# A change to a kernel

A Trainium2 kernel in raw Bass. Each change is traced through the code before it is run; then its result is given, and at the end why.

## The kernel

This version passes the check below.

~~~python
import concourse.bass as bass
from concourse import mybir
from contextlib import ExitStack
def xattn_ffn_program(
    nc: bass.Bass,
    x_tok: bass.AP,
    x_feat: bass.AP,
    ctx_kt: bass.AP,
    ids_kt: bass.AP,
    w_experts: bass.AP,
    w_ffn: bass.AP,
    out_feat: bass.AP,
):
    f32 = mybir.dt.float32
    f32r = mybir.dt.float32r
    i32 = mybir.dt.int32
    ALU = mybir.AluOpType
    ACT = mybir.ActivationFunctionType
    P = 128
    E = w_experts.shape[1]
    T = x_feat.shape[1]
    N = 512
    HALVES = T // N
    TPH = N // P
    STEPS = HALVES * E
    CH = w_experts.shape[2] // 2 // P
    M = STEPS * CH
    FC = w_ffn.shape[1] // 3 // P
    J = HALVES * FC
    LAG = 2
    SHARED = [0, 2 * HALVES - 1]
    BY_POOL = 2
    WARM = 16
    EPS = 1e-5
    SCALE = 1.0 / 127.0
    with ExitStack() as ctx:
        def sb(name, shape, dt=f32):
            return ctx.enter_context(nc.sbuf_tensor(name, shape, dt))
        def bank(name):
            return ctx.enter_context(nc.psum_tensor(name, [P, N], f32))
        def sem(name):
            return ctx.enter_context(nc.semaphore(name))
        xt = sb("xt", [P, T // P, P])
        acc = sb("acc", [P, T])
        cw = sb("cw", [P, T])
        ids = sb("ids", [P, T], i32)
        we = sb("we", [P, E, 2 * CH * P])
        wf = sb("wf", [P, 3 * FC * P], i32)
        ident = sb("ident", [P, P])
        ones = sb("ones", [P, P], f32r)
        neg_half = sb("neg_half", [P, TPH])
        warm = sb("warm", [P, 1])
        zero = sb("zero", [P, N], f32r)
        stats = sb("stats", [P, 2 * HALVES, TPH, 6])
        mv = sb("mv", [P, 2 * HALVES, TPH, 2])
        veps = sb("veps", [P, 2 * HALVES, TPH])
        rstd = sb("rstd", [P, 2 * HALVES, TPH])
        shift = sb("shift", [P, 2 * HALVES, TPH // 2])
        xn = sb("xn", [P, 2, TPH, P])
        nh = sb("nh", [P, 2 * HALVES, N], f32r)
        nl = sb("nl", [P, 2 * HALVES, N], f32r)
        weh = sb("weh", [P, E, 2 * CH * P], f32r)
        wel = sb("wel", [P, E, 2 * CH * P], f32r)
        wff = sb("wff", [P, 3 * FC * P])
        wfh = sb("wfh", [P, 3 * FC * P], f32r)
        wfl = sb("wfl", [P, 3 * FC * P], f32r)
        chl = sb("chl", [P, T], f32r)
        MR = 3
        msk = sb("msk", [P, MR, N], f32r)
        gbc = sb("gbc", [P, 2, N])
        gated = sb("gated", [P, 2, N])
        HR = 4
        hh = sb("hh", [P, HR, N], f32r)
        hl = sb("hl", [P, HR, N], f32r)
        sg = sb("sg", [P, 2, N])
        prod = sb("prod", [P, 2, N])
        fh = sb("fh", [P, J, N], f32r)
        fl = sb("fl", [P, J, N], f32r)
        res = sb("res", [P, T])
        hid = [bank(f"hid{i}") for i in range(HR)]
        outp = [bank(f"outp{i}") for i in range(2)]
        gate_ps = bank("gate_ps")
        tr_ps = bank("tr_ps")
        x0_in = [sem(f"x0_in{i}") for i in range(2)]
        x1_in = sem("x1_in")
        cw_in = [sem(f"cw_in{h}") for h in range(HALVES)]
        ids_in = [sem(f"ids_in{h}") for h in range(HALVES)]
        we_in = [sem(f"we_in{e}") for e in range(E)]
        wf_in = sem("wf_in")
        acc_in = sem("acc_in")
        zeroed = sem("zeroed")
        ident_ready = sem("ident_ready")
        consts_ready = sem("consts_ready")
        stats_ready = sem("stats_ready")
        aggr_ready = sem("aggr_ready")
        veps_ready = sem("veps_ready")
        rstd_ready = sem("rstd_ready")
        norm_ready = sem("norm_ready")
        y_turned = sem("y_turned")
        shift_ready = sem("shift_ready")
        norm_act_ready = sem("norm_act_ready")
        n_turned = sem("n_turned")
        nh_ready = sem("nh_ready")
        nl_ready = sem("nl_ready")
        w_hi = sem("w_hi")
        w_float = sem("w_float")
        w_lo = sem("w_lo")
        acc_last = sem("acc_last")
        zero_ready = sem("zero_ready")
        chi_ready = sem("chi_ready")
        chl_ready = sem("chl_ready")
        mask_ready = sem("mask_ready")
        gate_done = sem("gate_done")
        gbc_ready = sem("gbc_ready")
        hid_done = sem("hid_done")
        hh_ready = sem("hh_ready")
        hl_ready = sem("hl_ready")
        out_done = sem("out_done")
        gated_ready = sem("gated_ready")
        acc_done = sem("acc_done")
        up_done = sem("up_done")
        sg_ready = sem("sg_ready")
        prod_ready = sem("prod_ready")
        fh_ready = sem("fh_ready")
        fl_pool_ready = sem("fl_pool_ready")
        fl_ready = sem("fl_ready")
        down_done = sem("down_done")
        res_ready = sem("res_ready")
        stored = sem("stored")
        block = ctx.enter_context(nc.Block())
        def turned_tile(h, j):
            if h == HALVES - 1 and j >= TPH // 2:
                return gate_ps[:, (j - TPH // 2) * P:(j - TPH // 2 + 1) * P]
            return tr_ps[:, j * P:(j + 1) * P]
        def half(t, h):
            return t[:, h * N:(h + 1) * N]
        @block.sync
        def _(sp):
            def load_routing(h):
                sp.dma_start(half(cw, h), half(ctx_kt, h)).then_inc(cw_in[h], 16)
                sp.dma_start(half(ids, h), half(ids_kt, h)).then_inc(ids_in[h], 16)
            def load_expert(e):
                sp.dma_start(we[:, e, :], w_experts[:, e, :]).then_inc(we_in[e], 16)
            for t in range(0, TPH, 2):
                sp.dma_start(xt[:, t:t + 2, :], x_tok[:, t:t + 2, :]).then_inc(x0_in[t // 2], 16)
            load_expert(0)
            load_routing(0)
            load_expert(1)
            sp.dma_start(xt[:, TPH:2 * TPH, :], x_tok[:, TPH:2 * TPH, :]).then_inc(x1_in, 16)
            load_expert(2)
            sp.dma_start(acc[:, :], x_feat).then_inc(acc_in, 16)
            for e in range(3, E):
                load_expert(e)
            load_routing(1)
            sp.dma_start(wf[:, :], w_ffn).then_inc(wf_in, 16)
            for h in range(HALVES):
                sp.wait_ge(res_ready, h + 1)
                sp.dma_start(half(out_feat, h), half(res, h)).then_inc(stored, 16)
            sp.wait_ge(stored, 16 * HALVES)
        @block.gpsimd
        def _(pool):
            def lo_expert(e):
                pool.wait_ge(w_hi, e + 1)
                nc.gpsimd.tensor_tensor(wel[:, e, :], we[:, e, :], weh[:, e, :].bitcast(f32),
                                        ALU.subtract).then_inc(w_lo, 1)
            def lo_ffn(b):
                pool.wait_ge(w_float, b + 1)
                pool.wait_ge(w_hi, E + b + 1)
                c = slice(b * FC * P, (b + 1) * FC * P)
                nc.gpsimd.tensor_tensor(wfl[:, c], wff[:, c], wfh[:, c].bitcast(f32),
                                        ALU.subtract).then_inc(w_lo, 1)
            def reciprocal_root(g):
                pool.wait_ge(veps_ready, g + 1)
                nc.gpsimd.tensor_tensor(rstd[:, g, :], veps[:, g, :], neg_half[:, :],
                                        ALU.pow).then_inc(rstd_ready, 1)
            def lo_prod(j):
                pool.wait_ge(fh_ready, j + 1)
                nc.gpsimd.tensor_tensor(fl[:, j, :], prod[:, j % 2, :], fh[:, j, :].bitcast(f32),
                                        ALU.subtract).then_inc(fl_pool_ready, 1)
            def accumulate(n):
                h = n // E
                if n == 0:
                    pool.wait_ge(acc_in, 16)
                else:
                    pool.wait_ge(acc_done, n)
                pool.wait_ge(gated_ready, n + 1)
                nc.gpsimd.tensor_tensor(half(acc, h), half(acc, h), gated[:, n % 2, :],
                                        ALU.add).then_inc(acc_done, 1)
            nc.gpsimd.memset(zero[:, :].bitcast(f32), 0.0).then_inc(zero_ready, 1)
            nc.gpsimd.memset(ident[:, :], 0.0).then_inc(zeroed, 1)
            nc.gpsimd.memset(neg_half[:, :], -0.5).then_inc(zeroed, 1)
            nc.gpsimd.memset(ones[:, :].bitcast(f32), 1.0).then_inc(consts_ready, 1)
            pool.wait_ge(zeroed, 2)
            nc.gpsimd.affine_select(out=ident[:, :], in_=ident[:, :], compare_op=ALU.not_equal, fill=1.0,
                                    base=0, pattern=[[-1, P]], channel_multiplier=1).then_inc(ident_ready, 1)
            reciprocal_root(0)
            lo_expert(0)
            lo_expert(1)
            reciprocal_root(1)
            lo_expert(2)
            for n in range(STEPS - 1):
                if 3 <= n + 3 < E:
                    lo_expert(n + 3)
                if E + 3 <= n < E + 6:
                    lo_ffn(n - E - 3)
                accumulate(n)
                if n == E + 1:
                    reciprocal_root(HALVES)
            reciprocal_root(HALVES + 1)
            for j in range(BY_POOL):
                lo_prod(j)
        @block.scalar
        def _(act):
            def hi_expert(e):
                act.wait_ge(we_in[e], 16)
                nc.scalar.activation(weh[:, e, :], we[:, e, :], ACT.Copy).then_inc(w_hi, 1)
            def hi_ffn(b):
                if b == 0:
                    act.wait_ge(wf_in, 16)
                c = slice(b * FC * P, (b + 1) * FC * P)
                nc.scalar.activation(wff[:, c], wf[:, c], ACT.Copy).then_inc(w_float, 1)
                nc.scalar.activation(wfh[:, c], wf[:, c], ACT.Copy).then_inc(w_hi, 1)
            def hi_norm(g):
                act.wait_ge(n_turned, g + 1)
                nc.scalar.activation(nh[:, g, :], tr_ps[:, :], ACT.Copy).then_inc(nh_ready, 1)
            def normalise(g):
                act.wait_ge(shift_ready, SHARED.index(g) + 1)
                act.wait_ge(rstd_ready, g + 1)
                if g >= 2:
                    act.wait_ge(n_turned, g - 1)
                for j in range(TPH // 2, TPH):
                    src = xt[:, g * TPH + j, :] if g < HALVES else turned_tile(g - HALVES, j)
                    nc.scalar.activation(xn[:, g % 2, j, :], src, ACT.Identity,
                                         bias=shift[:, g, j - TPH // 2:j - TPH // 2 + 1],
                                         scale=rstd[:, g, j:j + 1]).then_inc(norm_act_ready, 1)
            def gate_copy(n):
                act.wait_ge(gate_done, n + 1)
                if n >= 2:
                    act.wait_ge(gated_ready, n - 1)
                nc.scalar.activation(gbc[:, n % 2, :], gate_ps[:, :], ACT.Copy).then_inc(gbc_ready, 1)
            def hi_hidden(m):
                act.wait_ge(hid_done, m + 1)
                if m >= HR:
                    act.wait_ge(out_done, m - HR + 1)
                nc.scalar.activation(hh[:, m % HR, :], hid[m % HR][:, :], ACT.Relu).then_inc(hh_ready, 1)
            def silu(j):
                act.wait_ge(up_done, 2 * j + 1)
                if j >= 2:
                    act.wait_ge(prod_ready, j - 1)
                nc.scalar.activation(sg[:, j % 2, :], hid[2 * j % HR][:, :], ACT.Silu,
                                     scale=SCALE).then_inc(sg_ready, 1)
            def hi_prod(j):
                act.wait_ge(prod_ready, j + 1)
                nc.scalar.activation(fh[:, j, :], prod[:, j % 2, :], ACT.Copy).then_inc(fh_ready, 1)
            act.wait_ge(consts_ready, 1)
            nc.scalar.activation(warm[:, :], ones[:, 0:1].bitcast(f32), ACT.Silu)
            hi_expert(0)
            normalise(0)
            hi_norm(0)
            hi_expert(1)
            hi_expert(2)
            for m in range(M):
                if m == 9:
                    hi_norm(1)
                if m == 27:
                    hi_norm(2)
                hi_hidden(m)
                if m % 2 == 0:
                    gate_copy(m // 2)
                else:
                    if m // 2 + 3 < E:
                        hi_expert(m // 2 + 3)
                    if E <= m // 2 + 1 < E + 3:
                        hi_ffn(m // 2 + 1 - E)
            silu(0)
            silu(1)
            hi_prod(0)
            hi_prod(1)
            normalise(3)
            silu(2)
            hi_norm(3)
            hi_prod(2)
            for j in range(FC, J):
                silu(j)
                hi_prod(j)
        @block.vector
        def _(dve):
            def layernorm_stats(g):
                if g == 1:
                    dve.wait_ge(x1_in, 16)
                elif g >= HALVES:
                    dve.wait_ge(y_turned, g - HALVES + 1)
                for j in range(TPH):
                    if g == 0 and j % 2 == 0:
                        dve.wait_ge(x0_in[j // 2], 16)
                    src = xt[:, g * TPH + j, :] if g < HALVES else turned_tile(g - HALVES, j)
                    nc.vector.bn_stats(stats[:, g, j, :], src).then_inc(stats_ready, 1)
                for j in range(TPH):
                    dve.wait_ge(stats_ready, g * TPH + j + 1)
                    nc.vector.bn_aggr(mv[:, g, j, :], stats[:, g, j, :]).then_inc(aggr_ready, 1)
                dve.wait_ge(aggr_ready, (g + 1) * TPH)
                nc.vector.tensor_scalar(veps[:, g, :], mv[:, g, :, 1], EPS, None, ALU.add).then_inc(veps_ready, 1)
            def normalise(g):
                dve.wait_ge(rstd_ready, g + 1)
                if g >= 2:
                    dve.wait_ge(n_turned, g - 1)
                tiles = range(TPH)
                if g in SHARED:
                    tiles = range(TPH // 2)
                    nc.vector.scalar_tensor_tensor(out=shift[:, g, :], in0=mv[:, g, TPH // 2:, 0], scalar=-1.0,
                                                   in1=rstd[:, g, TPH // 2:], op0=ALU.mult,
                                                   op1=ALU.mult).then_inc(shift_ready, 1)
                for j in tiles:
                    src = xt[:, g * TPH + j, :] if g < HALVES else turned_tile(g - HALVES, j)
                    nc.vector.tensor_scalar(xn[:, g % 2, j, :], src, mv[:, g, j, 0:1], rstd[:, g, j:j + 1],
                                            ALU.subtract, ALU.mult).then_inc(norm_ready, 1)
            def lo_norm(g):
                dve.wait_ge(nh_ready, g + 1)
                nc.vector.tensor_tensor(nl[:, g, :], tr_ps[:, :], nh[:, g, :].bitcast(f32),
                                        ALU.subtract).then_inc(nl_ready, 1)
            def split_routing(h):
                dve.wait_ge(cw_in[h], 16)
                nc.vector.tensor_copy(half(chl, h), half(cw, h)).then_inc(chi_ready, 1)
                dve.wait_ge(chi_ready, h + 1)
                low = chl[P // 2:P, h * N:(h + 1) * N]
                nc.vector.tensor_tensor(low, cw[P // 2:P, h * N:(h + 1) * N], low.bitcast(f32),
                                        ALU.subtract).then_inc(chl_ready, 1)
            def mask(n):
                h = n // E
                if n % E == 0:
                    dve.wait_ge(ids_in[h], 16)
                    dve.wait_ge(chl_ready, h + 1)
                if n >= MR:
                    dve.wait_ge(gate_done, n - MR + 1)
                nc.vector.scalar_tensor_tensor(out=msk[:, n % MR, :], in0=half(ids, h), scalar=float(n % E),
                                               in1=half(chl, h).bitcast(f32),
                                               op0=ALU.is_equal, op1=ALU.mult).then_inc(mask_ready, 1)
            def lo_hidden(m):
                dve.wait_ge(hh_ready, m + 1)
                nc.vector.scalar_tensor_tensor(out=hl[:, m % HR, :], in0=hid[m % HR][:, :], scalar=0.0,
                                               in1=hh[:, m % HR, :].bitcast(f32),
                                               op0=ALU.max, op1=ALU.subtract).then_inc(hl_ready, 1)
            def apply_gate(n):
                dve.wait_ge(out_done, 2 * n + 2)
                dve.wait_ge(gbc_ready, n + 1)
                if n >= 2:
                    dve.wait_ge(acc_done, n - 1)
                nc.vector.tensor_tensor(gated[:, n % 2, :], outp[n % 2][:, :], gbc[:, n % 2, :],
                                        ALU.mult).then_inc(gated_ready, 1)
            def accumulate_last():
                dve.wait_ge(acc_done, STEPS - 1)
                dve.wait_ge(gated_ready, STEPS)
                nc.vector.tensor_tensor(half(acc, 1), half(acc, 1), gated[:, (STEPS - 1) % 2, :],
                                        ALU.add).then_inc(acc_last, 1)
            def multiply(j):
                dve.wait_ge(up_done, 2 * j + 2)
                dve.wait_ge(sg_ready, j + 1)
                if j >= 2:
                    if j - 2 < BY_POOL:
                        dve.wait_ge(fl_pool_ready, j - 1)
                    else:
                        dve.wait_ge(fl_ready, j - 1 - BY_POOL)
                nc.vector.tensor_tensor(prod[:, j % 2, :], hid[(2 * j + 1) % HR][:, :], sg[:, j % 2, :],
                                        ALU.mult).then_inc(prod_ready, 1)
            def lo_prod(j):
                dve.wait_ge(fh_ready, j + 1)
                nc.vector.tensor_tensor(fl[:, j, :], prod[:, j % 2, :], fh[:, j, :].bitcast(f32),
                                        ALU.subtract).then_inc(fl_ready, 1)
            def finish(h):
                dve.wait_ge(down_done, FC * (h + 1))
                nc.vector.scalar_tensor_tensor(out=half(res, h), in0=outp[h][:, :], scalar=SCALE * SCALE,
                                               in1=half(acc, h), op0=ALU.mult, op1=ALU.add).then_inc(res_ready, 1)
            layernorm_stats(0)
            normalise(0)
            split_routing(0)
            mask(0)
            lo_norm(0)
            mask(1)
            layernorm_stats(1)
            for m in range(M):
                if m == 5:
                    normalise(1)
                if m == 9:
                    lo_norm(1)
                if m == 11:
                    split_routing(1)
                if m == 20:
                    layernorm_stats(2)
                if m == 24:
                    normalise(2)
                if m == 27:
                    lo_norm(2)
                lo_hidden(m)
                if m % 2 == 0:
                    if m // 2 + 2 < STEPS:
                        mask(m // 2 + 2)
                elif m >= 3:
                    apply_gate((m - 3) // 2)
            apply_gate(STEPS - 1)
            accumulate_last()
            layernorm_stats(3)
            multiply(0)
            multiply(1)
            normalise(3)
            multiply(2)
            lo_norm(3)
            lo_prod(2)
            for j in range(FC, J):
                multiply(j)
                lo_prod(j)
                if j == FC:
                    finish(0)
            finish(1)
        @block.tensor
        def _(pe):
            def turn_norm(g):
                if g == 0:
                    pe.wait_ge(ident_ready, 1)
                else:
                    pe.wait_ge(nl_ready, g)
                done = sum(TPH // 2 if i in SHARED else TPH for i in range(g + 1))
                pe.wait_ge(norm_ready, done)
                if g in SHARED:
                    pe.wait_ge(norm_act_ready, TPH // 2 * (SHARED.index(g) + 1))
                for j in range(TPH):
                    last = nc.tensor.transpose(tr_ps[:, j * P:(j + 1) * P], xn[:, g % 2, j, :], ident[:, :])
                last.then_inc(n_turned, 1)
            def turn_y(h):
                pe.wait_ge(nl_ready, HALVES + h)
                if h == HALVES - 1:
                    pe.wait_ge(gbc_ready, STEPS)
                if h == 0:
                    pe.wait_ge(acc_done, E)
                else:
                    pe.wait_ge(acc_last, 1)
                for j in range(TPH):
                    c = h * N + j * P
                    last = nc.tensor.transpose(turned_tile(h, j), acc[:, c:c + P], ident[:, :])
                last.then_inc(y_turned, 1)
            def gate(n):
                if n == 0:
                    pe.wait_ge(consts_ready, 1)
                else:
                    pe.wait_ge(gbc_ready, n)
                pe.wait_ge(mask_ready, n + 1)
                nc.tensor.matmul(gate_ps[:, :], ones[:, :], msk[:, n % MR, :],
                                 start=True, stop=True).then_inc(gate_done, 1)
            def warm_up():
                pe.wait_ge(zero_ready, 1)
                for _ in range(WARM):
                    nc.tensor.matmul(outp[1][:, :], zero[:, 0:P], zero[:, :], start=True, stop=True)
            def by_hi(dst, wh, wl, xh, start=True):
                nc.tensor.matmul(dst, wh, xh, start=start, stop=False)
                nc.tensor.matmul(dst, wl, xh, start=False, stop=False)
            def by_lo(dst, wh, xl, stop=True):
                return nc.tensor.matmul(dst, wh, xl, start=False, stop=stop)
            def first_product(m):
                n, c = m // CH, m % CH
                h, e = n // E, n % E
                if c == 0 and h == 0:
                    pe.wait_ge(w_lo, e + 1)
                if m % (M // HALVES) == 0:
                    pe.wait_ge(nh_ready, h + 1)
                if m >= HR:
                    pe.wait_ge(hl_ready, m - HR + 1)
                w = slice(c * P, (c + 1) * P)
                by_hi(hid[m % HR][:, :], weh[:, e, w], wel[:, e, w], nh[:, h, :])
                if m % (M // HALVES) == 0:
                    pe.wait_ge(nl_ready, h + 1)
                by_lo(hid[m % HR][:, :], weh[:, e, w], nl[:, h, :]).then_inc(hid_done, 1)
            def second_product(m):
                n, c = m // CH, m % CH
                e = n % E
                if c == 0 and n >= 2:
                    pe.wait_ge(gated_ready, n - 1)
                pe.wait_ge(hh_ready, m + 1)
                w = slice((CH + c) * P, (CH + c + 1) * P)
                by_hi(outp[n % 2][:, :], weh[:, e, w], wel[:, e, w], hh[:, m % HR, :], start=(c == 0))
                pe.wait_ge(hl_ready, m + 1)
                by_lo(outp[n % 2][:, :], weh[:, e, w], hl[:, m % HR, :], stop=(c == CH - 1)).then_inc(out_done, 1)
            def gate_up(j):
                h, c = j // FC, j % FC
                if j < 2:
                    pe.wait_ge(hl_ready, M - 2 + 2 * j)
                else:
                    pe.wait_ge(prod_ready, j - 1)
                if j == 0:
                    pe.wait_ge(w_lo, E + 3)
                g = HALVES + h
                if c == 0:
                    pe.wait_ge(nh_ready, g + 1)
                    pe.wait_ge(nl_ready, g + 1)
                for b in range(2):
                    w = slice((b * FC + c) * P, (b * FC + c + 1) * P)
                    by_hi(hid[(2 * j + b) % HR][:, :], wfh[:, w], wfl[:, w], nh[:, g, :])
                    by_lo(hid[(2 * j + b) % HR][:, :], wfh[:, w], nl[:, g, :]).then_inc(up_done, 1)
            def down(j):
                h, c = j // FC, j % FC
                if c == 0:
                    pe.wait_ge(gated_ready, STEPS - 1 + h)
                w = slice((2 * FC + c) * P, (2 * FC + c + 1) * P)
                pe.wait_ge(fh_ready, j + 1)
                by_hi(outp[h][:, :], wfh[:, w], wfl[:, w], fh[:, j, :], start=(c == 0))
                if j < BY_POOL:
                    pe.wait_ge(fl_pool_ready, j + 1)
                else:
                    pe.wait_ge(fl_ready, j - BY_POOL + 1)
                by_lo(outp[h][:, :], wfh[:, w], fl[:, j, :], stop=(c == FC - 1)).then_inc(down_done, 1)
            warm_up()
            turn_norm(0)
            for m in range(M + LAG):
                if m == 8:
                    turn_norm(1)
                if m == 20:
                    turn_y(0)
                if m == 26:
                    turn_norm(2)
                if m < M:
                    first_product(m)
                    if m % CH == 0:
                        gate(m // CH)
                if m >= LAG:
                    second_product(m - LAG)
            gate_up(0)
            gate_up(1)
            turn_y(1)
            gate_up(2)
            down(0)
            down(1)
            turn_norm(3)
            down(2)
            gate_up(3)
            gate_up(4)
            gate_up(5)
            down(3)
            down(4)
            down(5)
def kernel(x, ctx_512, itok_BxS2xS_0_7, L0_xattn_proj_in, L0_xattn_proj_out,
           L0_ffn_w_gate, L0_ffn_w_up, L0_ffn_w_down):
    import numpy as np
    import concourse.bacc as bacc
    from concourse import mybir
    from concourse.bass_utils import run_bass_kernel_spmd
    P = 128
    x = np.asarray(x)
    B, S, D = x.shape
    T = B * S
    win, wout = np.asarray(L0_xattn_proj_in), np.asarray(L0_xattn_proj_out)
    E, HID, _ = win.shape
    CH = HID // P
    rows = x.reshape(T, D)
    w_experts = np.concatenate(
        [win.transpose(2, 0, 1), wout.reshape(E, D, CH, P).transpose(3, 0, 2, 1).reshape(P, E, CH * D)], axis=2)
    down = np.asarray(L0_ffn_w_down).T
    w_ffn = np.concatenate(
        [np.asarray(L0_ffn_w_gate).T, np.asarray(L0_ffn_w_up).T,
         down.reshape(-1, P, D).transpose(1, 0, 2).reshape(P, -1)], axis=1)
    def choices_first(a):
        a = np.asarray(a).transpose(1, 0, 2).reshape(-1, T)
        return np.concatenate([a, a], axis=0)
    arrays = {
        "x_tok": rows.reshape(T // P, P, D).transpose(1, 0, 2),
        "x_feat": rows.T,
        "ctx_kt": choices_first(ctx_512),
        "ids_kt": choices_first(itok_BxS2xS_0_7),
        "w_experts": w_experts,
        "w_ffn": w_ffn,
    }
    arrays = {k: np.ascontiguousarray(v) for k, v in arrays.items()}
    nc = bacc.Bacc("TRN2", target_bir_lowering=False, num_devices=1)
    ins = [nc.dram_tensor(k, v.shape, mybir.dt.from_np(v.dtype), kind="ExternalInput").ap()
           for k, v in arrays.items()]
    out = nc.dram_tensor("out_feat", (D, T), mybir.dt.float32, kind="ExternalOutput").ap()
    xattn_ffn_program(nc, *ins, out)
    r = run_bass_kernel_spmd(nc, [arrays], core_ids=[0])
    return np.ascontiguousarray(r.results[0]["out_feat"].T).reshape(B, S, D)
~~~

## The check

Each version is built for the chip and then run in the instruction-level simulator with its race detector on. The run must end, and the outputs must be finite and agree with the reference within bounds. A version can fail by a data race, a semaphore race, a deadlock, NaN or inf, wrong values, a read of memory that it has not written, or a refusal by the build. The simulator fills memory that was never written with NaN and refuses most reads of bytes that still belong to an earlier tile. The race detector takes semaphore waits and drains, with what follows from them, as order. Queue order serves between TensorE's matmuls and transposes, except in the row-tile case below; on another engine it does not order a compute instruction's write after an earlier compute instruction's read, whatever the distance. It also counts as data races, when nothing orders them, two engines on one PSUM bank and 32-partition quadrant, reads included; two matmuls from different row tiles of one tiling mode into one bank and quadrant; and two Pool instructions in which different Q7 cores both read or both write the same 16 partitions, the cores being counted from each operand's start partition. A wait on an engine's compute instruction covers its earlier compute instructions. Most reads of SBUF or PSUM bytes last written under another tensor's name are refused, padding included.

## Change 1, to the kernel above

~~~diff
--- before.py
+++ after.py
@@ -28,9 +28,10 @@
     FC = w_ffn.shape[1] // 3 // P
     J = HALVES * FC
     LAG = 2
-    SHARED = [0, 2 * HALVES - 1]
+    BY_DVE = [2, 0, 0, 2]
     BY_POOL = 2
-    WARM = 16
+    PIECES = 2
+    WARM = 11
     EPS = 1e-5
     SCALE = 1.0 / 127.0
     with ExitStack() as ctx:
@@ -55,7 +56,7 @@
         mv = sb("mv", [P, 2 * HALVES, TPH, 2])
         veps = sb("veps", [P, 2 * HALVES, TPH])
         rstd = sb("rstd", [P, 2 * HALVES, TPH])
-        shift = sb("shift", [P, 2 * HALVES, TPH // 2])
+        shift = sb("shift", [P, 2 * HALVES, TPH])
         xn = sb("xn", [P, 2, TPH, P])
         nh = sb("nh", [P, 2 * HALVES, N], f32r)
         nl = sb("nl", [P, 2 * HALVES, N], f32r)
@@ -132,6 +133,8 @@
             if h == HALVES - 1 and j >= TPH // 2:
                 return gate_ps[:, (j - TPH // 2) * P:(j - TPH // 2 + 1) * P]
             return tr_ps[:, j * P:(j + 1) * P]
+        def columns(q):
+            return slice(0, N) if q is None else slice(q * N // PIECES, (q + 1) * N // PIECES)
         def half(t, h):
             return t[:, h * N:(h + 1) * N]
         @block.sync
@@ -153,10 +156,13 @@
                 load_expert(e)
             load_routing(1)
             sp.dma_start(wf[:, :], w_ffn).then_inc(wf_in, 16)
-            for h in range(HALVES):
-                sp.wait_ge(res_ready, h + 1)
-                sp.dma_start(half(out_feat, h), half(res, h)).then_inc(stored, 16)
-            sp.wait_ge(stored, 16 * HALVES)
+            sp.wait_ge(res_ready, 1)
+            sp.dma_start(half(out_feat, 0), half(res, 0)).then_inc(stored, 16)
+            for q in range(PIECES):
+                sp.wait_ge(res_ready, 2 + q)
+                c = columns(q)
+                sp.dma_start(half(out_feat, 1)[:, c], half(res, 1)[:, c]).then_inc(stored, 16)
+            sp.wait_ge(stored, 16 * (1 + PIECES))
         @block.gpsimd
         def _(pool):
             def lo_expert(e):
@@ -206,9 +212,9 @@
                 accumulate(n)
                 if n == E + 1:
                     reciprocal_root(HALVES)
+            lo_prod(0)
             reciprocal_root(HALVES + 1)
-            for j in range(BY_POOL):
-                lo_prod(j)
+            lo_prod(1)
         @block.scalar
         def _(act):
             def hi_expert(e):
@@ -224,14 +230,14 @@
                 act.wait_ge(n_turned, g + 1)
                 nc.scalar.activation(nh[:, g, :], tr_ps[:, :], ACT.Copy).then_inc(nh_ready, 1)
             def normalise(g):
-                act.wait_ge(shift_ready, SHARED.index(g) + 1)
+                act.wait_ge(shift_ready, g + 1)
                 act.wait_ge(rstd_ready, g + 1)
                 if g >= 2:
                     act.wait_ge(n_turned, g - 1)
-                for j in range(TPH // 2, TPH):
+                for j in range(BY_DVE[g], TPH):
                     src = xt[:, g * TPH + j, :] if g < HALVES else turned_tile(g - HALVES, j)
                     nc.scalar.activation(xn[:, g % 2, j, :], src, ACT.Identity,
-                                         bias=shift[:, g, j - TPH // 2:j - TPH // 2 + 1],
+                                         bias=shift[:, g, j:j + 1],
                                          scale=rstd[:, g, j:j + 1]).then_inc(norm_act_ready, 1)
             def gate_copy(n):
                 act.wait_ge(gate_done, n + 1)
@@ -249,9 +255,10 @@
                     act.wait_ge(prod_ready, j - 1)
                 nc.scalar.activation(sg[:, j % 2, :], hid[2 * j % HR][:, :], ACT.Silu,
                                      scale=SCALE).then_inc(sg_ready, 1)
-            def hi_prod(j):
-                act.wait_ge(prod_ready, j + 1)
-                nc.scalar.activation(fh[:, j, :], prod[:, j % 2, :], ACT.Copy).then_inc(fh_ready, 1)
+            def hi_prod(j, q=None):
+                act.wait_ge(prod_ready, j + 1 + (q or 0))
+                c = columns(q)
+                nc.scalar.activation(fh[:, j, c], prod[:, j % 2, c], ACT.Copy).then_inc(fh_ready, 1)
             act.wait_ge(consts_ready, 1)
             nc.scalar.activation(warm[:, :], ones[:, 0:1].bitcast(f32), ACT.Silu)
             hi_expert(0)
@@ -260,8 +267,12 @@
             hi_expert(1)
             hi_expert(2)
             for m in range(M):
-                if m == 9:
+                if m == 7:
+                    normalise(1)
+                if m == 11:
                     hi_norm(1)
+                if m == 23:
+                    normalise(2)
                 if m == 27:
                     hi_norm(2)
                 hi_hidden(m)
@@ -273,16 +284,19 @@
                     if E <= m // 2 + 1 < E + 3:
                         hi_ffn(m // 2 + 1 - E)
             silu(0)
+            hi_prod(0)
             silu(1)
-            hi_prod(0)
+            silu(2)
             hi_prod(1)
             normalise(3)
-            silu(2)
             hi_norm(3)
             hi_prod(2)
-            for j in range(FC, J):
+            for j in range(FC, J - 1):
                 silu(j)
                 hi_prod(j)
+            silu(J - 1)
+            for q in range(PIECES):
+                hi_prod(J - 1, q)
         @block.vector
         def _(dve):
             def layernorm_stats(g):
@@ -302,15 +316,12 @@
                 nc.vector.tensor_scalar(veps[:, g, :], mv[:, g, :, 1], EPS, None, ALU.add).then_inc(veps_ready, 1)
             def normalise(g):
                 dve.wait_ge(rstd_ready, g + 1)
-                if g >= 2:
+                if g >= 2 and BY_DVE[g]:
                     dve.wait_ge(n_turned, g - 1)
-                tiles = range(TPH)
-                if g in SHARED:
-                    tiles = range(TPH // 2)
-                    nc.vector.scalar_tensor_tensor(out=shift[:, g, :], in0=mv[:, g, TPH // 2:, 0], scalar=-1.0,
-                                                   in1=rstd[:, g, TPH // 2:], op0=ALU.mult,
-                                                   op1=ALU.mult).then_inc(shift_ready, 1)
-                for j in tiles:
+                nc.vector.scalar_tensor_tensor(out=shift[:, g, :], in0=mv[:, g, :, 0], scalar=-1.0,
+                                               in1=rstd[:, g, :], op0=ALU.mult,
+                                               op1=ALU.mult).then_inc(shift_ready, 1)
+                for j in range(BY_DVE[g]):
                     src = xt[:, g * TPH + j, :] if g < HALVES else turned_tile(g - HALVES, j)
                     nc.vector.tensor_scalar(xn[:, g % 2, j, :], src, mv[:, g, j, 0:1], rstd[:, g, j:j + 1],
                                             ALU.subtract, ALU.mult).then_inc(norm_ready, 1)
@@ -352,7 +363,7 @@
                 dve.wait_ge(gated_ready, STEPS)
                 nc.vector.tensor_tensor(half(acc, 1), half(acc, 1), gated[:, (STEPS - 1) % 2, :],
                                         ALU.add).then_inc(acc_last, 1)
-            def multiply(j):
+            def multiply(j, q=None):
                 dve.wait_ge(up_done, 2 * j + 2)
                 dve.wait_ge(sg_ready, j + 1)
                 if j >= 2:
@@ -360,57 +371,68 @@
                         dve.wait_ge(fl_pool_ready, j - 1)
                     else:
                         dve.wait_ge(fl_ready, j - 1 - BY_POOL)
-                nc.vector.tensor_tensor(prod[:, j % 2, :], hid[(2 * j + 1) % HR][:, :], sg[:, j % 2, :],
+                c = columns(q)
+                nc.vector.tensor_tensor(prod[:, j % 2, c], hid[(2 * j + 1) % HR][:, c], sg[:, j % 2, c],
                                         ALU.mult).then_inc(prod_ready, 1)
-            def lo_prod(j):
-                dve.wait_ge(fh_ready, j + 1)
-                nc.vector.tensor_tensor(fl[:, j, :], prod[:, j % 2, :], fh[:, j, :].bitcast(f32),
+            def lo_prod(j, q=None):
+                dve.wait_ge(fh_ready, j + 1 + (q or 0))
+                c = columns(q)
+                nc.vector.tensor_tensor(fl[:, j, c], prod[:, j % 2, c], fh[:, j, c].bitcast(f32),
                                         ALU.subtract).then_inc(fl_ready, 1)
-            def finish(h):
-                dve.wait_ge(down_done, FC * (h + 1))
-                nc.vector.scalar_tensor_tensor(out=half(res, h), in0=outp[h][:, :], scalar=SCALE * SCALE,
-                                               in1=half(acc, h), op0=ALU.mult, op1=ALU.add).then_inc(res_ready, 1)
+            def finish(h, q=None):
+                dve.wait_ge(down_done, FC * (h + 1) + (q or 0))
+                c = columns(q)
+                nc.vector.scalar_tensor_tensor(out=half(res, h)[:, c], in0=outp[h][:, c], scalar=SCALE * SCALE,
+                                               in1=half(acc, h)[:, c], op0=ALU.mult,
+                                               op1=ALU.add).then_inc(res_ready, 1)
             layernorm_stats(0)
             normalise(0)
             split_routing(0)
             mask(0)
             lo_norm(0)
-            mask(1)
-            layernorm_stats(1)
             for m in range(M):
-                if m == 5:
+                if m == 3:
+                    layernorm_stats(1)
+                if m == 6:
                     normalise(1)
-                if m == 9:
+                if m == 12:
                     lo_norm(1)
-                if m == 11:
+                if m == 8:
                     split_routing(1)
                 if m == 20:
                     layernorm_stats(2)
-                if m == 24:
+                if m == 23:
                     normalise(2)
-                if m == 27:
+                if m == 28:
                     lo_norm(2)
+                if m == M - 1:
+                    apply_gate(STEPS - 2)
                 lo_hidden(m)
                 if m % 2 == 0:
-                    if m // 2 + 2 < STEPS:
-                        mask(m // 2 + 2)
-                elif m >= 3:
+                    if m // 2 + 1 < STEPS:
+                        mask(m // 2 + 1)
+                elif 3 <= m < M - 1:
                     apply_gate((m - 3) // 2)
             apply_gate(STEPS - 1)
             accumulate_last()
+            multiply(0)
             layernorm_stats(3)
-            multiply(0)
             multiply(1)
+            multiply(2)
             normalise(3)
-            multiply(2)
             lo_norm(3)
             lo_prod(2)
-            for j in range(FC, J):
+            for j in range(FC, J - 1):
                 multiply(j)
                 lo_prod(j)
                 if j == FC:
                     finish(0)
-            finish(1)
+            for q in range(PIECES):
+                multiply(J - 1, q)
+            for q in range(PIECES):
+                lo_prod(J - 1, q)
+            for q in range(PIECES):
+                finish(1, q)
         @block.tensor
         def _(pe):
             def turn_norm(g):
@@ -418,10 +440,10 @@
                     pe.wait_ge(ident_ready, 1)
                 else:
                     pe.wait_ge(nl_ready, g)
-                done = sum(TPH // 2 if i in SHARED else TPH for i in range(g + 1))
-                pe.wait_ge(norm_ready, done)
-                if g in SHARED:
-                    pe.wait_ge(norm_act_ready, TPH // 2 * (SHARED.index(g) + 1))
+                if BY_DVE[g]:
+                    pe.wait_ge(norm_ready, sum(BY_DVE[:g + 1]))
+                if BY_DVE[g] < TPH:
+                    pe.wait_ge(norm_act_ready, TPH * (g + 1) - sum(BY_DVE[:g + 1]))
                 for j in range(TPH):
                     last = nc.tensor.transpose(tr_ps[:, j * P:(j + 1) * P], xn[:, g % 2, j, :], ident[:, :])
                 last.then_inc(n_turned, 1)
@@ -494,26 +516,28 @@
                     w = slice((b * FC + c) * P, (b * FC + c + 1) * P)
                     by_hi(hid[(2 * j + b) % HR][:, :], wfh[:, w], wfl[:, w], nh[:, g, :])
                     by_lo(hid[(2 * j + b) % HR][:, :], wfh[:, w], nl[:, g, :]).then_inc(up_done, 1)
-            def down(j):
+            def down(j, q=None):
                 h, c = j // FC, j % FC
                 if c == 0:
                     pe.wait_ge(gated_ready, STEPS - 1 + h)
                 w = slice((2 * FC + c) * P, (2 * FC + c + 1) * P)
-                pe.wait_ge(fh_ready, j + 1)
-                by_hi(outp[h][:, :], wfh[:, w], wfl[:, w], fh[:, j, :], start=(c == 0))
+                t = columns(q)
+                pe.wait_ge(fh_ready, j + 1 + (q or 0))
+                by_hi(outp[h][:, t], wfh[:, w], wfl[:, w], fh[:, j, t], start=(c == 0))
                 if j < BY_POOL:
                     pe.wait_ge(fl_pool_ready, j + 1)
                 else:
-                    pe.wait_ge(fl_ready, j - BY_POOL + 1)
-                by_lo(outp[h][:, :], wfh[:, w], fl[:, j, :], stop=(c == FC - 1)).then_inc(down_done, 1)
+                    pe.wait_ge(fl_ready, j - BY_POOL + 1 + (q or 0))
+                by_lo(outp[h][:, t], wfh[:, w], fl[:, j, t],
+                      stop=(c == FC - 1 and q in (None, PIECES - 1))).then_inc(down_done, 1)
             warm_up()
             turn_norm(0)
             for m in range(M + LAG):
-                if m == 8:
+                if m == 10:
                     turn_norm(1)
                 if m == 20:
                     turn_y(0)
-                if m == 26:
+                if m == 27:
                     turn_norm(2)
                 if m < M:
                     first_product(m)
@@ -526,15 +550,16 @@
             turn_y(1)
             gate_up(2)
             down(0)
+            turn_norm(3)
             down(1)
-            turn_norm(3)
+            gate_up(3)
             down(2)
-            gate_up(3)
             gate_up(4)
             gate_up(5)
             down(3)
             down(4)
-            down(5)
+            for q in range(PIECES):
+                down(5, q)
 def kernel(x, ctx_512, itok_BxS2xS_0_7, L0_xattn_proj_in, L0_xattn_proj_out,
            L0_ffn_w_gate, L0_ffn_w_up, L0_ffn_w_down):
     import numpy as np
~~~

### Trace

1. Hunks, in order.
 - Constants: `BY_DVE = [2, 0, 0, 2]` replaces `SHARED`; `PIECES = 2`; `WARM` 16 to 11.
 - `shift` widens to TPH columns; `columns(q)` is new.
 - SP: the second output half is stored in two pieces.
 - Pool: `lo_prod(0)` moves ahead of the last `reciprocal_root`.
 - ScalarE: `normalise` takes tiles `BY_DVE[g]..3`; `hi_prod` takes `q`; normalise(1) and normalise(2) appear at m=7 and 23; the tail is reordered.
 - VectorE: `normalise` computes the full shift; multiply, lo_prod and finish take `q`; masks come one step later; `apply_gate(14)` moves ahead of `lo_hidden(31)`; the tail is reordered.
 - TensorE: `turn_norm` counts; `down` takes `q`; turns move to m=10 and 27; the tail is reordered.

2. Sizes. `SHARED = [0, 2 * HALVES - 1]` against the four-entry `BY_DVE` gives HALVES=2, so T=1024 and TPH=4. The calls `gate_up(0..5)` give J=6 and FC=3; the `m // 2` indexing fits CH=2. The expert count is not printed; E=8 is taken for the trips below, giving STEPS=16 and M=32. The growth of `shift` is 32 bytes per partition.

3. Do the normalise counts agree? VectorE adds 2,0,0,2 to `norm_ready`; ScalarE adds 2,4,4,2 to `norm_act_ready`. `TPH * (g + 1) - sum(BY_DVE[:g + 1])` is 2, 6, 10, 12, and the `norm_ready` targets are 2 for g=0 and 4 for g=3. All match. `shift[:, g, j:j + 1]` lies in a row that VectorE writes in full before `shift_ready` g+1. ScalarE reads `xt` without a DMA wait of its own, but `shift_ready` follows the `bn_stats` that waited on `x0_in` or `x1_in`. Closed.

4. Half 0/1 turns: can the moved trips lock?
 - `layernorm_stats(1)` runs at VectorE m=3 and Pool's `reciprocal_root(1)` waits for it. Pool's `lo_expert(2)` then gives w_lo=3, which `first_product(4)` needs. VectorE reaches m=3 with hidden 0..2 only, for which w_lo=2 is enough.
 - VectorE `normalise(1)` at m=6 precedes ScalarE's at m=7; TensorE `turn_norm(1)` at m=10 then finds 6; `hi_norm(1)` at m=11 and `lo_norm(1)` at m=12 follow, and `first_product(16)` needs both.
 - VectorE's new `mask(m // 2 + 1)` at m=2n-2 precedes `gate(n)` at TensorE m=2n. `mask(n)` waits `gate_done` n-2, reached at TensorE m=2n-6.
 No cycle.

5. Second layer, h=0. `turn_y(0)` at m=20 needs `acc_done` 8; `apply_gate(7)` ran at VectorE m=17. Pool reaches `reciprocal_root(2)` after `accumulate(9)`, whose `gated_ready` 10 comes from VectorE m=21, before `normalise(2)` at m=23. ScalarE then reads `tr_ps` after `shift_ready` 3, which follows VectorE's statistics reads. `turn_norm(2)` waits `norm_act_ready` 10 before overwriting. `lo_norm(2)` waits `nh_ready` 3, so the two readers of `tr_ps` never meet.

6. `apply_gate(14)` ahead of `lo_hidden(31)`: it waits `out_done` 30, that is `second_product(29)` at TensorE m=31. That needs hl_ready 30, given at VectorE m=29; `first_product(31)` needs only hl_ready 28. No cycle.

7. Tail, unsplit part.
 - VectorE `multiply(0)` waits up_done 2 and sg_ready 1, both met before `turn_y(1)`. ScalarE `hi_prod(0)` and Pool `lo_prod(0)` give fl_pool_ready 1, which `multiply(2)` needs before reusing prod slot 0.
 - `silu(2)` reads hid[0]; `gate_up(2)` waited prod_ready 1, after `silu(0)` and `multiply(0)`.
 - Pool `reciprocal_root(3)` waits veps_ready 4 from `layernorm_stats(3)`, which waits y_turned 2. VectorE's `normalise(3)` follows `multiply(2)`, whose up_done 6 comes from `gate_up(2)`, ahead of `turn_norm(3)`.
 - For g=3 VectorE reads tiles 0,1 in `tr_ps` and ScalarE tiles 2,3 in `gate_ps`: separate banks.
 - `down(1)` after `turn_norm(3)` has fh_ready 2 and fl_pool_ready 2. `gate_up(3)` has nh_ready and nl_ready 4; `down(2)` has fl_ready 1; `finish(0)` has down_done 3.
 - `multiply(3)` waits fl_pool_ready 2, `multiply(4)` fl_ready 1. No cycle.

8. Tail, split counts. prod_ready becomes 6, 7 for multiply(5,0) and (5,1); `j + 1 + (q or 0)` waits 6, 7. fh_ready is then 6, 7. fl_ready is 1,2,3 for j=2,3,4 and 4,5 for the pieces; `j - BY_POOL + 1 + (q or 0)` waits 4, 5. down_done is 5 after `down(4)`, then 6 and 7; finish(1,q) waits 6, 7. res_ready 2, 3 match SP's waits, and stored ends at 48. All counts agree. In SBUF the two pieces are disjoint columns of `prod`, `fh` and `fl`.

9. Does splitting keep PSUM safe? `outp[1]` is [P, 512] fp32, 2 KiB, one bank. Piece 0 is columns 0:256 and piece 1 columns 256:512 of that same bank, on all four quadrants.
 TensorE runs `down(5,0)` (down_done 6), then `down(5,1)`: `by_hi(outp[h][:, t], ...)` after fh_ready 7 and `by_lo` after fl_ready 5.
 VectorE runs lo_prod(5,0), lo_prod(5,1), then finish(1,0), whose `dve.wait_ge(down_done, FC * (h + 1) + (q or 0))` is `down_done >= 6`. It reads `in0=outp[h][:, c]`, columns 0:256.

10. What orders finish(1,0) against down(5,1)? From TensorE to VectorE, the wait at 6 covers `down(5,0)` and earlier only; 7 is waited for by finish(1,1), afterwards. From VectorE to TensorE, `fl_ready` 5 is posted by `lo_prod(5,1)`, which precedes finish(1,0) in the queue, so it says nothing of that read. `res_ready` is awaited only by SP. Thus both the `by_hi` pair and the `by_lo` of piece 1 are unordered with the VectorE read of piece 0.
 Do the disjoint columns help? The Trainium skill's page "PSUM — Partial Sum Buffer" states that a TensorE write and a VectorE read on one bank and quadrant collide even at disjoint columns, and asks for guarding by bank and quadrant. The check counts this as a data race. The suspicion stands.

11. Remaining places. finish(1,1) waits 7, after the last matmul. For h=1, c=2, `start=(c == 0)` is False for both pieces, so no written bits are cleared and accumulation is sound. hid[3] is read by VectorE alone in multiply(5,q), after sg_ready 6 and up_done 12. `WARM` 11 still writes only `outp[1]`, later restarted by TensorE in queue order.

12. Weighing. Counts and values hold, and no deadlock was found. The fault found is structural: finish(1,0) reads bank `outp[1]` while the matmuls of `down(5,1)` may write it, with no wait in either direction. A detector working from semaphore order should report it whatever the timing. The forecast is a data race on a PSUM bank.

Verdict before the run: it fails with a data race (chance of passing: 4 in 100).

### Result

The version failed with a data race.

~~~text
PsumBankConflict: PSUM bank conflict (core 0): DVE READ(outp1) and the earlier PE WRITE(outp1) both use PSUM bank 5, partitions 0-31, and nothing orders them: the earlier instruction is PE instruction #300 and engine DVE is only synchronized with PE instructions through #297.
Prior Instruction I-1183 :  PE Matmult wait:S[fl_ready]>=5 out=[dt.float32@outp1_set+256:[[512, 128], [1, 256]]] in=[dt.float32r@fl_set+2816:[[3072, 128], [1, 256]], dt.float32r@wfh_set+1024:[[1152, 128], [1, 128]]] start_tensor_calc=False stop_tensor_calc=True tile_size=(128, 128) tile_position=(0, 0)  update:S[down_done]++1
Current Instruction I-686 : DVE TensorScalarPtr wait:S[down_done]>=6 out=[dt.float32@res_set+512:[[1024, 128], [1, 256]]] in=[dt.float32@outp1_set:[[512, 128], [1, 256]], 0.00006200012400024799, dt.float32@acc_set+512:[[1024, 128], [1, 256]]] op0=AluOpType.mult reverse0=False op1=AluOpType.add reverse1=False apply_transpose=False is_tensor_scalar_addr=False is_scalar_tensor_tensor=True is_tensor_tensor_scan=False negate_second_output=False  update:S[res_ready]++1
~~~

## Trying a fix

Step 10 found it. PE #300 is the `by_lo` of `down(5, 1)`; the DVE read is `finish(1, 0)`, whose `down_done>=6` covers PE only through #297, the end of `down(5, 0)`. Both use bank 5. The read must wait for 7, the last write there.

~~~diff
--- before.py
+++ after.py
@@ -381,5 +381,5 @@
                                         ALU.subtract).then_inc(fl_ready, 1)
             def finish(h, q=None):
-                dve.wait_ge(down_done, FC * (h + 1) + (q or 0))
+                dve.wait_ge(down_done, FC * (h + 1) + (0 if q is None else PIECES - 1))
                 c = columns(q)
                 nc.vector.scalar_tensor_tensor(out=half(res, h)[:, c], in0=outp[h][:, c], scalar=SCALE * SCALE,
~~~

Both `finish(1, q)` calls now wait for `down_done` 7, so every TensorE write to `outp[1]` precedes either read; `finish(0)` still waits for 3. No cycle arises: `down(5, 1)` needs only `fh_ready` 7 and `fl_ready` 5, both posted without `finish(1, 0)`. The split products, result pieces and stores remain. The remaining risk is a race elsewhere that the first report hid, but the other tail reads of `hid`, `tr_ps` and `gate_ps` have covering waits. Chance of passing: 94 in 100.

The patched version passed the check.

The patched version passed, so the run bears out the cause; it was not run on a chip. The patch cures the fault: the added wait orders the last matmuls into the bank before the first read. It gives up the overlap of `finish(1, 0)` with `down(5, 1)`; the split products and stores stay. Another place to mend is `down`, with a separate bank for piece 1's columns in `down(3)` to `down(5)`. The kernel's tensors take all eight banks, so that bank would have to be reused, for example `gate_ps`, whose last reads are covered by the waits of `turn_norm(3)`; `down(3)` and `down(4)` would have to be split and `finish(1, 1)` would read the other bank.

## Why change 1 failed

The rule comes from the check, and the PSUM skill page agrees: two engines on one bank and quadrant need an order, even at disjoint columns. In the original kernel the unsplit `finish(1)` waited for all six down products.

A chip is exposed too: the skill page reports PSUM_COLLISION and wrong read data for overlapping accesses. Whether these two overlap in time there is not run.

The trace in hindsight. Steps 9 and 10 decided it, and they hold. Step 10's wider claim, that the by_hi pair of piece 1 is unordered as well, fits the PE numbers: three matmuls, 298 to 300, follow the last one that VectorE had waited for.

Step 2's E=8 and CH=2 rest on shapes left out; the deciding counts need neither. The failing run stopped at this conflict. The patched version keeps the earlier reordering, so its pass supports the closures of steps 3 to 7 in the simulator. The down_done 6 and fl_ready 5 of step 8 agree with the two waits in the message; its other counts are not shown there.

To carry over. When a PSUM result is split by columns so that one piece can be read while the next is still being multiplied, check, against a bank conflict, that the pieces lie in different banks, or that waits order each read against every matmul into the shared bank and quadrants; here the read waits for the last matmul.
